# A change to a kernel

A Trainium2 kernel in raw Bass. Each change is traced through the code before it is run; then its result is given, and at the end why.

## The inputs

The reference program's inputs, by name, type and shape:

~~~text
L0_attn_x: float32 [16, 512, 128]
L0_attn_gate_w: float32 [8, 128]
L0_attn_q_w: float32 [128, 128]
L0_attn_k_w: float32 [8, 128, 128]
L0_attn_v_w: float32 [8, 128, 128]
L0_attn_fmq1_w: float32 [16, 16]
L0_attn_fmq2_w: float32 [16, 16]
L0_attn_fmk1_w: float32 [16, 16]
L0_attn_fmk2_w: float32 [16, 16]
L0_attn_norm_w: float32 [16]
L0_attn_o_w: float32 [128, 128]
L0_ffn_lin0_w: float32 [128, 128]
L0_ffn_lin0_b: float32 [128]
L0_ffn_swi1_w1: float32 [128, 128]
L0_ffn_swi1_b1: float32 [128]
L0_ffn_swi1_w2: float32 [128, 128]
L0_ffn_swi1_b2: float32 [128]
L0_ffn_gate_w: float32 [8, 128]
L0_ffn_exp_w1: float32 [8, 128, 128]
L0_ffn_exp_w3: float32 [8, 128, 128]
L0_ffn_exp_w2: float32 [8, 128, 128]
L0_ffn_sh_w1: float32 [128, 256]
L0_ffn_sh_w3: float32 [128, 256]
L0_ffn_sh_w2: float32 [256, 128]
L0_ffn_lin1_w: float32 [128, 128]
L0_ffn_lin1_b: float32 [128]
L0_ffn_swi2_w1: float32 [128, 128]
L0_ffn_swi2_b1: float32 [128]
L0_ffn_swi2_w2: float32 [128, 128]
L0_ffn_swi2_b2: float32 [128]
L0_c: float32 [16, 128]
L0_wmod: float32 [128, 768]
~~~

## The kernel

This version passes the check below. Parts that the changes do not touch are left out, as marked.

~~~python
from contextlib import ExitStack
import concourse.bass as bass
from concourse import mybir
ALU = mybir.AluOpType
ACT = mybir.ActivationFunctionType
AX = mybir.AxisListType
F32 = mybir.dt.float32
F32R = mybir.dt.float32r
BF16 = mybir.dt.bfloat16
U32 = mybir.dt.uint32
I32 = mybir.dt.int32
P = 128
D = 128
NB = 16
S = 512
NT = S // P
TILES = NB * NT
E = 8
TOPA = 2
TOPF = 4
CAP = 256
H = 8
DK = 16
ROW = 2 * D
KV = 3 * P
SUPER = (4, 4, 4, 4)
BLOCKS = tuple(-(-(NT * TOPA * n + E - 1) // 4) * 4 for n in SUPER)
NS = len(SUPER)
B0 = tuple(sum(SUPER[:s]) for s in range(NS + 1))
C0 = tuple(sum(BLOCKS[:s]) for s in range(NS + 1))
NBK = C0[NS]
PAIRS = NBK // 2
SH = 2
EPS = 1e-5
BIG = 1.0e4
LOW = -1.0e30
ZW = 1024
def bcast(ap, shape):
    return ap.to_broadcast(shape) if hasattr(ap, "to_broadcast") else ap.broadcast_to(shape)
def past(eng, semaphore, value):
    if not isinstance(value, int) or value > 0:
        eng.wait_ge(semaphore, value)
def adaln_block(nc, x, gate_wT, q_w, k_w, v_wT, fmT, norm_c, o_wT, lin0, lin0_b, s1w1, s1b1, s1w2, s1b2, fgateT,
                ew1, ew3, ew2, shw1, shw3, shw2, lin1, lin1_b, s2w1, s2b1, s2w2, s2b2, cT, wmod, out):
    ctx = ExitStack()
    with ctx:
        def sb(name, shape, dt=F32):
            return ctx.enter_context(nc.sbuf_tensor(name, shape, dt))
        def sem(name):
            return ctx.enter_context(nc.semaphore(name))
        hs = [nc.dram_tensor(f"routed_rows{s}", [BLOCKS[s] * P, ROW], F32, kind="Internal").ap() for s in range(NS)]
        orow = [nc.dram_tensor(f"attended_rows{s}", [BLOCKS[s] * P, D], F32, kind="Internal").ap() for s in range(NS)]
        cw = nc.dram_tensor("weight_rows", [NB, E * NT, P], F32, kind="Internal").ap()
        bank = [ctx.enter_context(nc.psum_tensor(f"bank{i}", [P, 512], F32)) for i in range(4)]
        wide = ctx.enter_context(nc.psum_tensor("wide", [P, 4, 512], F32))
        bank += [wide[:, i, :] for i in range(4)]
        PASSES = ((0, 0), (1, 0), (0, 1))
# ... lines 58 to 74 left out
        idxs = sb("idxs", [P, TILES, TOPA], U32)
# ... lines 76 to 81 left out
        def pb(name, shape, dt=F32):
            return pa.enter_context(nc.sbuf_tensor(name, shape, dt))
# ... lines 84 to 88 left out
        zero = ph.enter_context(nc.sbuf_tensor("zero", [P, 1, ZW], F32))
        sel127 = ph.enter_context(nc.sbuf_tensor("sel127", [P, P], F32))
        slot = ph.enter_context(nc.sbuf_tensor("slot", [P, NBK], F32))
        first = ph.enter_context(nc.sbuf_tensor("first", [P, NBK], F32))
        steps128 = ph.enter_context(nc.sbuf_tensor("steps128", [P, NT * max(SUPER)], F32))
        before = ph.enter_context(nc.sbuf_tensor("before", [P, E, E], F32))
        tri = ph.enter_context(nc.sbuf_tensor("tri", [P, P], BF16))
        ones = ph.enter_context(nc.sbuf_tensor("ones", [P, P], BF16))
        lg = ph.enter_context(nc.sbuf_tensor("lg", [P, TILES, E], F32))
        stats = ph.enter_context(nc.sbuf_tensor("stats", [P, TILES, 6], F32))
        mean = ph.enter_context(nc.sbuf_tensor("mean", [P, TILES], F32))
        rstd = ph.enter_context(nc.sbuf_tensor("rstd", [P, TILES], F32))
        q1T = ph.enter_context(nc.sbuf_tensor("q1T", [P, P], F32))
        q2T = ph.enter_context(nc.sbuf_tensor("q2T", [P, P], F32))
        kw_raw = ph.enter_context(nc.sbuf_tensor("kw_raw", [P, E, P], F32))
        q_raw = ph.enter_context(nc.sbuf_tensor("q_raw", [P, P], F32))
        fm = ph.enter_context(nc.sbuf_tensor("fm", [P, 4, P], F32))
        cT_s = ph.enter_context(nc.sbuf_tensor("cT_s", [P, NB], F32))
        wmod_s = ph.enter_context(nc.sbuf_tensor("wmod_s", [P, 6 * P], F32))
        normc = ph.enter_context(nc.sbuf_tensor("normc", [P, 1], F32))
        sgn = ph.enter_context(nc.sbuf_tensor("sgn", [P, NB], F32))
        xh = ph.enter_context(nc.sbuf_tensor("xh", [P, 2, NT, D], F32))
        hT = ph.enter_context(nc.sbuf_tensor("hT", [P, 2, S], F32))
        q1s = ph.enter_context(nc.sbuf_tensor("q1s", [P, 2, S], F32))
        qT = ph.enter_context(nc.sbuf_tensor("qT", [P, 2, S], F32))
        tw = [ph.enter_context(nc.sbuf_tensor(f"tw{i}", [P, TILES, E], F32)) for i in range(4)]
        ta = [ph.enter_context(nc.sbuf_tensor(f"ta{i}", [P, TILES], F32)) for i in range(3)]
        selp = ph.enter_context(nc.sbuf_tensor("selp", [P, TILES, E], F32))
        selb = ph.enter_context(nc.sbuf_tensor("selb", [P, TILES, E], BF16))
        counts = ph.enter_context(nc.sbuf_tensor("counts", [P, E, NT * max(SUPER)], F32))
        nblk = ph.enter_context(nc.sbuf_tensor("nblk", [P, E], F32))
        shift = ph.enter_context(nc.sbuf_tensor("shift", [P, E, E], F32))
        base = ph.enter_context(nc.sbuf_tensor("base", [P, E], F32))
        segend = ph.enter_context(nc.sbuf_tensor("segend", [P, max(SUPER), E], F32))
        segbeg = ph.enter_context(nc.sbuf_tensor("segbeg", [P, max(SUPER), E], F32))
        limit = ph.enter_context(nc.sbuf_tensor("limit", [P, max(SUPER), E], F32))
        within = ph.enter_context(nc.sbuf_tensor("within", [P, max(BLOCKS), max(SUPER) * E], F32))
        ends = ph.enter_context(nc.sbuf_tensor("ends", [P, NBK], F32))
        gap = ph.enter_context(nc.sbuf_tensor("gap", [P, NBK], F32))
        which = ph.enter_context(nc.sbuf_tensor("which", [P, NBK], F32))
        MASKS = 18 + 2 * NS
        NW0, NW1 = 7, 1 + 6 + 6 + 8
        PARTS = ((0, 1), (1, NS))
# ... lines 132 to 170 left out
        def scatter(pool, t, k):
            s = sum(t >= NT * b for b in B0[1:])
            pool.indirect_dma_start(hs[s], bass.IndirectOffsetOnAxis(idxs[:, t, k:k + 1], 0), hq[:, t, :], None,
                                    bounds_check=BLOCKS[s] * P - 1, oob_is_err=False).then_inc(s_scat[s], 16)
        def newton(dve, link, dev, var, y, t):
            link(dve.reciprocal(y, dev))
            link(dve.tensor_tensor(t, y, y, ALU.mult))
            link(dve.tensor_tensor(t, t, var, ALU.mult))
            link(dve.tensor_scalar(t, t, -0.5, 1.5, ALU.mult, ALU.add))
            link(dve.tensor_tensor(y, y, t, ALU.mult))
        def norm_stats(dve, link, var, t):
            link(dve.tensor_tensor(mean[:, :], stats[:, :, 1], stats[:, :, 4], ALU.add))
            link(dve.tensor_scalar(mean[:, :], mean[:, :], 0.5, None, ALU.mult))
            link(dve.tensor_tensor(t, stats[:, :, 1], stats[:, :, 4], ALU.subtract))
            link(dve.tensor_tensor(t, t, t, ALU.mult))
            link(dve.tensor_scalar(t, t, 0.25, EPS, ALU.mult, ALU.add))
            link(dve.tensor_tensor(var, stats[:, :, 2], stats[:, :, 5], ALU.add))
            link(dve.scalar_tensor_tensor(out=var, in0=var, scalar=1.0 / D, in1=t, op0=ALU.mult, op1=ALU.add))
        def pick(dve, link, left, first, t, m):
            n = left.shape[1]
            link(dve.tensor_reduce(m, left, AX.X, ALU.max))
            mb = m.unsqueeze(2).to_broadcast([P, n, E])
            link(dve.tensor_tensor(t, left, mb, ALU.is_equal))
            link(dve.tensor_tensor(t, t, eslot[:, :].unsqueeze(1).to_broadcast([P, n, E]), ALU.mult))
            link(dve.tensor_reduce(m, t, AX.X, ALU.max))
            link(dve.tensor_tensor(first, t, mb, ALU.is_equal))
        with nc.Block() as block:
            @block.sync
            def _(sp):
# ... lines 200 to 208 left out
                def zero_rows(s):
                    zr = BLOCKS[s] * ROW // ZW
                    sp.dma_start(hs[s].rearrange("(p r) w -> p (r w)", p=P)
                                 .rearrange("p (r w) -> p r w", w=ZW),
                                 zero[:, :, :].to_broadcast([P, zr, ZW])).then_inc(s_z[s], 16)
# ... lines 214 to 229 left out
                for s in range(NS):
                    sp.wait_ge(s_z[s], 16)
            def steps(eng, step, halfway=None, late=None):
                for i in range(2):
                    step(i, i, i)
# ... lines 235 to 249 left out
                def link(ins):
                    made[0] += 1
                    ins.then_inc(s_mask, 1)
                    pool.wait_ge(s_mask, made[0])
# ... lines 254 to 302 left out
            def _(act):
# ... lines 304 to 314 left out
                act.wait_ge(s_mods, 1)
                def step(i, u, at):
                    if at < NB:
                        act.wait_ge(s_xT, i + 1)
                        act.activation(hT[:, u, :], bank[0][:, :], ACT.Identity, bias=mods[:, 0, bass.ds(i, 1)],
                                       scale=mods[:, 1, bass.ds(i, 1)]).then_inc(s_hT, 1)
                    if at:
                        act.wait_ge(s_hb, i)
# ... lines 323 to 332 left out
                def split_weights():
                    act.wait_ge(s_w1, 16 * NW1)
                    for w, parts in ((w1s, w1p), (w3s, w3p), (w2s, w2p)):
                        act.activation(parts[:, 0, :, :], w[:, :, :], ACT.Copy).then_inc(s_wh, 1)
                steps(act, step, split_weights, lambda: act.wait_ge(s_wl, 3))
                for n, (s0, s1) in enumerate(PARTS):
                    tiles = slice(NT * B0[s0], NT * B0[s1])
# ... lines 340 to 342 left out
            def _(pe):
# ... lines 344 to 360 left out
                pe.wait_ge(s_mods, 1)
                def step(i, u, at):
                    if at < NB:
                        pe.wait_ge(s_xh, i + 1)
# ... lines 365 to 410 left out
            def _(dve):
                count = [0]
                def link(ins):
                    count[0] += 1
                    ins.then_inc(s_ch, 1)
                    dve.wait_ge(s_ch, count[0])
                def stats_of(n):
                    q = TILES // 4
                    dve.wait_ge(s_x[n], 16)
                    with dve.Fori(n * q // NT, (n + 1) * q // NT) as tt:
                        for i in range(NT):
                            dve.bn_stats(stats[:, NT * tt + i, :], x_all[:, NT * tt + i, :]).then_inc(s_ch, 1)
                    count[0] += q
# ... lines 424 to 448 left out
                def normalise(b, u):
                    past(dve, s_xT, b - 1)
                    for k in range(NT):
                        t = b * NT + k
                        ins = dve.tensor_scalar(xh[:, u, k, :], x_all[:, t, :], mean[:, bass.ds(t, 1)],
                                                rstd[:, bass.ds(t, 1)], ALU.subtract, ALU.mult)
                    ins.then_inc(s_xh, 1)
                def step(i, u, at):
                    if at < NB - 1:
                        normalise(i + 1, 1 - u)
                    if at:
                        dve.wait_ge(s_lgp, i)
                        dve.tensor_copy(lg[:, bass.ds((i - 1) * NT, NT), :],
                                        bank[1][:, 0:NT * E].rearrange("p (i e) -> p i e", e=E)).then_inc(s_lg, 1)
                    if at < NB:
                        dve.wait_ge(s_q1, i + 1)
                        past(dve, s_qb, i - 1)
                        dve.scalar_tensor_tensor(out=qT[:, u, :], in0=bank[3 + 2 * u][:, :], scalar=DK ** -0.5,
                                                 in1=q1s[:, u, :], op0=ALU.mult, op1=ALU.mult).then_inc(s_qf, 1)
# ... lines 468 to 565 left out
        def kept(name, shape, dt=F32):
            return pp.enter_context(nc.sbuf_tensor(name, shape, dt))
        gst = kept("gst", [P, 2, NT * TOPA, D])
        NV = NT * H + NT
        var = kept("var", [P, NV])
# ... lines 571 to 579 left out
        RT = 4 * NT
# ... lines 581 to 585 left out
        h_all = hq[:, :, D:ROW]
        s_os = [sem("attended_stored0"), sem("attended_stored1")]
        s_g = [sem("rows_gathered0"), sem("rows_gathered1")]
        s_gw = sem("rows_weighted")
        s_gs = sem("rows_summed")
        s_gq = sem("sums_squared")
        s_cc = sem("combine_chain")
        s_on = sem("heads_normalised")
        s_onT = sem("heads_turned")
        s_onc = sem("heads_copied")
        s_y = sem("projected")
        s_yc = sem("gated")
        s_yT = sem("gated_turned")
        s_x2 = sem("residual_added")
        s_ne = sem("norm_statistics")
        s_nv = sem("norm_variance")
# ... lines 602 to 604 left out
        s_fT = sem("ff_turned")
        s_fh = sem("ff_modulated")
        s_l0 = sem("ff_linear")
        s_l0c = sem("ff_linear_copied")
        s_w1 = sem("ff_gate_product")
        s_sg = sem("ff_gate")
        s_w2 = sem("ff_up_product")
        s_h2 = sem("ff_hidden")
        s_rl = sem("router_products")
        s_rlc = sem("router_copied")
        s_rk = sem("router_chain")
        s_x1 = sem("router_exponent")
        s_wt = sem("weights_turned")
        s_wc = sem("weights_copied")
        s_cw = sem("weights_spread")
        PERIOD, GATHER, CHAIN, ROUTE = 10, 19, 10, 33
        J1 = [C0[1] + 46 + PERIOD * b for b in range(NB)]
        assert all(J1[B0[s]] - GATHER >= C0[s + 1] + 3 for s in range(NS))
        def at(step, slot, batches=NB):
            b, rest = divmod(slot - step - J1[0], PERIOD)
            return b if rest == 0 and 0 <= b < batches else None
        def group(step, slot):
            b = at(step + 16, slot)
            return b // 4 if b is not None and b % 4 == 3 else None
        def halves_of(b):
            return gst[:, b % 2, :, :].rearrange("p (i s) d -> p i s d", s=TOPA)
        def post_pool(pool, slot):
            for k in range(NT * TOPA):
                b = at(k - GATHER, slot)
                if b is not None:
                    u, s = b % 2, sum(b >= x for x in B0[1:])
                    if k == 0:
                        for i in range(2):
                            pool.wait_ge(s_os[i], 16 * ((C0[s + 1] // 2 + 1 - i) // 2))
                        if b >= 2:
                            pool.wait_ge(s_onT, b - 1)
                    t = b * NT + k // TOPA
                    pool.indirect_dma_start(gst[:, u, k, :], None, orow[s],
                                            bass.IndirectOffsetOnAxis(idxs[:, t, k % TOPA:k % TOPA + 1], 0),
                                            bounds_check=BLOCKS[s] * P - 1, oob_is_err=False).then_inc(s_g[u], 16)
        def post_act(act, slot):
            for half in range(2):
                b = at(half - 11, slot)
                if b is not None:
                    act.wait_ge(s_g[b % 2], 16 * NT * TOPA * (b // 2 + 1))
                    for k in range(4 * half, 4 * half + 4):
                        ins = act.activation(gst[:, b % 2, k, :], gst[:, b % 2, k, :], ACT.Copy,
                                             scale=wslot[:, b * NT + k // TOPA, k % TOPA:k % TOPA + 1])
                    ins.then_inc(s_gw, 1)
            b = at(-8, slot)
            if b is not None:
                act.wait_ge(s_gs, b + 1)
                act.activation(halves_of(b)[:, :, 1, :], halves_of(b)[:, :, 0, :], ACT.Square).then_inc(s_gq, 1)
            b = at(0, slot)
            if b is not None:
                act.wait_ge(s_onT, b + 1)
                act.activation(jt[:, :], bank[3][:, :], ACT.Copy).then_inc(s_onc, 1)
            b = at(1, slot)
            if b is not None:
                act.wait_ge(s_y, b + 1)
                act.activation(jm[:, :], bank[3][:, :], ACT.Copy, scale=mods[:, 2, b:b + 1]).then_inc(s_yc, 1)
            b = at(8, slot)
            if b is not None:
                act.wait_ge(s_no, b + 1)
                if b:
                    act.wait_ge(s_h2, b)
                for i in range(NT):
                    ins = act.activation(js[:, i * D:(i + 1) * D], x_all[:, b * NT + i, :], ACT.Identity,
                                         bias=offset[:, i:i + 1], scale=inv[:, NT * H + i:NT * H + i + 1])
                ins.then_inc(s_fx, 1)
            b = at(9, slot)
            if b is not None:
                act.wait_ge(s_fT, b + 1)
                act.activation(jh[:, :], bank[3][:, :], ACT.Identity, bias=mods[:, 3, b:b + 1],
                               scale=mods[:, 4, b:b + 1]).then_inc(s_fh, 1)
            b = at(13, slot)
            if b is not None:
                act.wait_ge(s_l0, b + 1)
                act.activation(jm[:, :], bank[3][:, :], ACT.Identity, bias=bias[:, 0:1]).then_inc(s_l0c, 1)
            b = at(14, slot)
            if b is not None:
                act.wait_ge(s_w1, b + 1)
                act.activation(js[:, :], bank[3][:, :], ACT.Silu, bias=bias[:, 1:2]).then_inc(s_sg, 1)
            r = group(2, slot)
            if r is not None:
                act.wait_ge(s_rk, ROUTE * r + 2)
                act.activation(ex[:, :, :], ex[:, :, :], ACT.Exp).then_inc(s_x1, 1)
            r = group(12, slot)
            if r is not None:
                act.wait_ge(s_wt, r + 1)
                if r:
                    act.wait_ge(s_cw, 16 * r)
                act.activation(wrow[:, :, :], bank[3][0:E * NT, :].rearrange("q (b t) -> q b t", t=P),
                               ACT.Copy).then_inc(s_wc, 1)
        def post_pe(pe, slot):
            def turn_job(src):
                for i in range(NT):
                    mm = pe.transpose(bank[3][:, i * P:(i + 1) * P], src[:, i, :], ident[:, :])
                return mm
            def by_tile(src):
                return src[:, :].rearrange("p (i d) -> p i d", d=D)
            def product(w, src):
                return pe.matmul(bank[3][:, :], w, src, start=True, stop=True)
            b = at(0, slot)
            if b is not None:
                pe.wait_ge(s_on, b + 1)
                if b:
                    pe.wait_ge(s_fh, b)
                turn_job(halves_of(b)[:, :, 1, :]).then_inc(s_onT, 1)
            b = at(1, slot)
            if b is not None:
                pe.wait_ge(s_onc, b + 1)
                product(oT[:, :], jt[:, :]).then_inc(s_y, 1)
            b = at(2, slot)
            if b is not None:
                pe.wait_ge(s_yc, b + 1)
                turn_job(by_tile(jm)).then_inc(s_yT, 1)
            b = at(9, slot)
            if b is not None:
                pe.wait_ge(s_fx, b + 1)
                pe.wait_ge(s_x2, b + 1)
                if b:
                    pe.wait_ge(s_rlc, b)
                if b >= 5 and b % 4 == 1:
                    pe.wait_ge(s_wc, (b - 5) // 4 + 1)
                turn_job(by_tile(js)).then_inc(s_fT, 1)
            b = at(13, slot)
            if b is not None:
                pe.wait_ge(s_fh, b + 1)
                if b + 1 < NB:
                    pe.wait_ge(s_x2, b + 2)
                product(mat[:, 0, :], jh[:, :]).then_inc(s_l0, 1)
            b = at(14, slot)
            if b is not None:
                pe.wait_ge(s_l0c, b + 1)
                product(mat[:, 1, :], jm[:, :]).then_inc(s_w1, 1)
            b = at(15, slot)
            if b is not None:
                pe.wait_ge(s_sg, b + 1)
                product(mat[:, 2, :], jm[:, :]).then_inc(s_w2, 1)
            b = at(16, slot)
            if b is not None:
                pe.wait_ge(s_h2, b + 1)
                for i in range(NT):
                    mm = pe.matmul(bank[3][:, i * E:(i + 1) * E], h_all[:, b * NT + i, :], gF[:, :],
                                   start=True, stop=True)
                mm.then_inc(s_rl, 1)
            r = group(12, slot)
            if r is not None:
                pe.wait_ge(s_rk, ROUTE * (r + 1))
                pe.wait_ge(s_rlc, min(4 * r + 5, NB))
                for i in range(4):
                    mm = pe.transpose(bank[3][0:E * NT, i * P:(i + 1) * P],
                                      wq[:, i, :, :].rearrange("p e i -> p (e i)"), ident[:, :])
                mm.then_inc(s_wt, 1)
        def post_freed(dve, slot):
            b = at(2, slot)
            if b is not None:
                dve.wait_ge(s_yT, b + 1)
                xb = x_all[:, b * NT:(b + 1) * NT, :]
                dve.tensor_tensor(xb, bank[3][:, :].rearrange("p (i d) -> p i d", d=D), xb, ALU.add).then_inc(s_x2, 1)
            b = at(15, slot)
            if b is not None:
                dve.wait_ge(s_w2, b + 1)
                dve.scalar_tensor_tensor(out=h_all[:, b * NT:(b + 1) * NT, :],
                                         in0=bank[3][:, :].rearrange("p (i d) -> p i d", d=D),
                                         scalar=bias[:, 2:3], in1=js[:, :].rearrange("p (i d) -> p i d", d=D),
                                         op0=ALU.add, op1=ALU.mult).then_inc(s_h2, 1)
            b = at(16, slot)
            if b is not None:
                dve.wait_ge(s_rl, b + 1)
                dve.tensor_copy(logit[:, b % 4 * NT:(b % 4 + 1) * NT, :],
                                bank[3][:, 0:NT * E].rearrange("p (i e) -> p i e", e=E)).then_inc(s_rlc, 1)
                dve.wait_ge(s_rlc, b + 1)
        def post_dve(dve, slot):
            def invert(b, lo, hi):
                r = slice(0 if b < NB else NT * H, NV if b else NT * H)
                y, v, t = inv[:, r], var[:, r], tmp[:, r]
                def link(n, ins):
                    ins.then_inc(s_nc, 1)
                    dve.wait_ge(s_nc, CHAIN * b + n)
                for n in range(lo, hi):
                    if n == 1:
# ... lines 788 to 791 left out
                    elif n % 3 == 0:
                        link(n, dve.scalar_tensor_tensor(out=t, in0=t, scalar=-0.5, in1=v, op0=ALU.mult,
                                                         op1=ALU.mult))
                    else:
                        link(n, dve.scalar_tensor_tensor(out=y, in0=t, scalar=1.5, in1=y, op0=ALU.add,
                                                         op1=ALU.mult))
            def route(r, part):
# ... lines 799 to 801 left out
                def link(n, ins):
                    ins.then_inc(s_rk, 1)
                    dve.wait_ge(s_rk, ROUTE * r + n)
                if part == 1:
                    link(1, dve.tensor_reduce(m, logits, AX.X, ALU.max))
                    link(2, dve.tensor_tensor(ex[:, :, :], logits, mb, ALU.subtract))
                elif part < 10:
                    k, later = divmod(part - 2, 2)
                    src = logits if k == 0 else left[:, :, :]
                    n = 2 + 7 * k
                    if not later:
# ... lines 813 to 816 left out
                        link(n + 4, dve.tensor_reduce(m, equal[:, :, :], AX.X, ALU.max))
                    else:
                        link(n + 5, dve.tensor_tensor(one[:, :, :], equal[:, :, :], mb, ALU.is_equal))
                        if k == 0:
                            link(n + 6, dve.tensor_copy(picked[:, :, :], one[:, :, :]))
                        else:
                            link(n + 6, dve.tensor_tensor(picked[:, :, :], picked[:, :, :], one[:, :, :], ALU.add))
                        if k < TOPF - 1:
# ... lines 825 to 854 left out
            if b is not None:
                dve.wait_ge(s_x2, b + 1)
                for i in range(NT):
                    ins = dve.bn_stats(bst[:, i, :], x_all[:, b * NT + i, :])
# ... lines 859 to 887 left out
        def store_weights(sp, r):
            sp.wait_ge(s_wc, r + 1)
            sp.dma_start(cw[4 * r:4 * r + 4].rearrange("b q t -> q b t"), wrow[:, :, :]).then_inc(s_cw, 16)
        s_cb = [sem("weight_rows_loaded0"), sem("weight_rows_loaded1")]
        def rows_of(u, lo, hi):
            return hq[:, (u * E + lo) * NT:(u * E + hi) * NT, 0:D]
        def load_weights(sp, b):
            if b % 4 == 0:
                sp.wait_ge(s_cw, 16 * (b // 4 + 1))
            sp.dma_start(rows_of(b % 2, 0, E),
                         cw[b].unsqueeze(0).to_broadcast([P, E * NT, P])).then_inc(s_cb[b % 2], 16)
        ph = ExitStack()
        def tb(name, shape, dt=F32):
            return ph.enter_context(nc.sbuf_tensor(name, shape, dt))
        rows = tb("rows", [P, 3, 2, ROW])
        turned = tb("turned", [P, 3, 2, 2, P])
# ... lines 904 to 932 left out
        def here(g):
            return 0 <= g < PAIRS
        def is_block(n):
            return 0 <= n < NBK
        ITERATIONS = range(-6, NBK)
        with nc.Block() as block:
# ... lines 939 to 941 left out
                def scatters(n):
                    for s in range(1, NS):
                        lo, hi = NT * TOPA * B0[s], NT * TOPA * B0[s + 1]
                        begin, end = C0[s - 1] - 6, C0[s] - 14
                        while lo <= sent[0] < hi and (sent[0] - lo) * (end - begin) <= (n - begin) * (hi - lo):
                            if sent[0] == lo:
                                pool.wait_ge(s_z[s], 16)
                            scatter(pool, sent[0] // TOPA, sent[0] % TOPA)
                            sent[0] += 1
# ... lines 951 to 957 left out
            def _(sp):
                hv = [t.rearrange("(g a p) w -> g p a w", a=2, p=P) for t in hs]
                ov = [t.rearrange("(g a p) d -> g p a d", a=2, p=P) for t in orow]
                def part(g):
                    s = sum(2 * g >= c for c in C0[1:])
                    return s, g - C0[s] // 2
                def load(g):
                    s, i = part(g)
                    if i == 0:
                        sp.wait_ge(s_scat[s], 16 * NT * TOPA * SUPER[s])
                    if g >= 3:
                        sp.wait_ge(s_t, g - 2)
                    sp.dma_start(rows[:, g % 3, :, :], hv[s][i]).then_inc(s_ld[g % 3], 16)
                def store(g):
                    sp.wait_ge(s_oe, g + 1)
                    s, i = part(g)
                    sp.dma_start(ov[s][i], ob[:, g % 2, :, :]).then_inc(s_os[g % 2], 16)
                for g in range(3):
                    load(g)
# ... lines 977 to 984 left out
            def _(act):
                def keep_turned(g):
                    act.wait_ge(s_t, g + 1)
                    if g >= 3:
                        act.wait_ge(s_s, 2 * g - 4)
                        act.wait_ge(s_qm, 2 * g - 4)
                    act.activation(turned[:, g % 3, :, :, :].rearrange("p k a c -> p (k a c)"), bank[0][:, :],
                                   ACT.Copy).then_inc(s_te, 1)
                def keep_products(n):
                    act.wait_ge(s_kv, n + 1)
                    if n >= 2:
                        act.wait_ge(s_kf, n - 1)
                    act.activation(k1s[:, n % 2, :], bank[1][:, 0:P], ACT.Copy)
                    if n >= 6:
                        act.wait_ge(s_o, n - 5)
                    act.activation(vx[:, n % 6, :, 0:DK], bank[1][:, P:2 * P].rearrange("q (h d) -> q h d", d=DK),
                                   ACT.Copy).then_inc(s_ve, 1)
                def split_heads(g):
                    act.wait_ge(s_kt, g + 1)
                    if g >= 2:
                        act.wait_ge(s_s, 2 * g - 2)
                    for par in range(2):
                        ins = act.activation(kx[:, g % 2, par, :], bank[0][:, 0:2 * P], ACT.Copy,
                                             scale=parity[:, par:par + 1])
                    ins.then_inc(s_kx, 1)
                def mask_k(n):
                    act.wait_ge(s_kf, n + 1)
                    if n >= 4:
                        act.wait_ge(s_st, (n - 4) // 2 + 1)
                    act.activation(km[:, n % 4, :], kf[:, n % 4, :], ACT.Copy,
                                   scale=kmask[:, n:n + 1]).then_inc(s_km, 1)
                def keep_outputs(g):
                    act.wait_ge(s_o, 2 * g + 2)
                    if g:
                        act.wait_ge(s_ot, g)
                    act.activation(oTs[:, :], bank[2][:, 0:2 * P], ACT.Copy).then_inc(s_oc, 1)
                def output_rows(g):
                    act.wait_ge(s_ot, g + 1)
                    act.wait_ge(s_kt, min(g + 3, PAIRS))
                    if g >= 2:
                        act.wait_ge(s_os[g % 2], 16 * (g // 2))
                    act.activation(ob[:, g % 2, :, :].rearrange("p a d -> p (a d)"), bank[0][:, 2 * P:4 * P],
                                   ACT.Copy).then_inc(s_oe, 1)
                act.activation(js[:, 0:1], bias[:, 1:2], ACT.Silu)
                act.wait_ge(s_vz, 1)
                for n in ITERATIONS:
# ... lines 1031 to 1038 left out
                    if odd and here(h):
                        output_rows(h)
                    if odd and here(h + 2):
                        split_heads(h + 2)
                    if is_block(n + 4):
                        mask_k(n + 4)
            @block.tensor
            def _(pe):
# ... lines 1047 to 1060 left out
                def keys_values(n):
                    if n % 4 == 0:
                        pe.load(place, expert[0:1, n:n + 4])
                    w = pe.snap(place[n % 4], min_val=0, max_val=(E - 1) * KV)
                    pe.wait_ge(s_te, n // 2 + 1)
                    if n:
                        pe.wait_ge(s_kf, n)
                    pe.matmul(bank[1][:, 0:KV], turned[:, n // 2 % 3, 0, n % 2, :], kvw[:, bass.ds(w, KV)], start=True,
                              stop=True).then_inc(s_kv, 1)
                def turn_k(g):
                    pe.wait_ge(s_te, min(g + 2, PAIRS))
                    for n in (2 * g, 2 * g + 1):
                        pe.wait_ge(s_kf, n + 1)
                        mm = pe.transpose(bank[0][:, n % 2 * P:(n % 2 + 1) * P], kf[:, n % 4, :], ident[:, :])
                    mm.then_inc(s_kt, 1)
                def turn_outputs(g):
                    pe.wait_ge(s_oc, g + 1)
                    pe.wait_ge(s_te, min(g + 4, PAIRS))
                    for a in range(2):
                        mm = pe.transpose(bank[0][:, (2 + a) * P:(3 + a) * P], oTs[:, a * P:(a + 1) * P], ident[:, :])
                    mm.then_inc(s_ot, 1)
                def scores(n):
                    pe.wait_ge(s_kx, n // 2 + 1)
                    if n:
                        pe.wait_ge(s_a, n)
                    a = n % 2
                    for par in range(2):
                        for p in range(4):
                            r = slice(32 * p, 32 * p + 32)
                            mm = pe.matmul(wide[:, p, par * P:(par + 1) * P], kx[r, n // 2 % 2, par, a * P:(a + 1) * P],
                                           turned[r, n // 2 % 3, 1, a, :], start=True, stop=True)
                    mm.then_inc(s_s, 1)
                def states(g, n):
                    for step, semaphore in ((0, s_onc), (1, s_yc), (2, s_x2), (9, s_fh), (13, s_l0c), (14, s_sg),
                                            (15, s_h2), (16, s_rlc)):
                        for slot in (n - 2, n - 1):
                            b = at(step, slot)
                            if b is not None:
                                pe.wait_ge(semaphore, b + 1)
                    for slot in (n - 2, n - 1):
                        if group(12, slot) is not None:
                            pe.wait_ge(s_wc, group(12, slot) + 1)
                    for m in (2 * g, 2 * g + 1):
                        pe.wait_ge(s_km, m + 1)
                        pe.wait_ge(s_ve, m + 1)
                        mm = pe.matmul(bank[3][:, m % 2 * P:(m % 2 + 1) * P], km[:, m % 4, :], vx[:, m % 6, :, 0:DK],
                                       start=True, stop=True)
                    mm.then_inc(s_st, 1)
                def carried(n):
                    if n >= 2:
                        pe.wait_ge(s_oc, n // 2)
                    pe.wait_ge(s_sm, n)
                    pe.wait_ge(s_qm, n + 1)
                    pe.matmul(bank[2][:, n % 2 * P:(n % 2 + 1) * P], sm[:, (n + 3) % 4, :], qm[:, n % 4, :],
                              start=(n % 2 == 0), stop=True, skip_group_check=True)
                def attend(n):
                    pe.wait_ge(s_a, n + 1)
                    v = vx[:, n % 6, :, :].rearrange("q h c -> q (h c)")
                    for par in range(2):
                        for p in range(4):
                            mm = pe.matmul(bank[2][32 * p:32 * p + 32, n % 2 * P:(n % 2 + 1) * P],
                                           v[:, (4 * p + par) * DK:(4 * p + par + 2) * DK],
                                           att[:, n % 2, p, par * P:(par + 1) * P], start=False, stop=True,
                                           skip_group_check=True)
                    mm.then_inc(s_o, 1)
                for n in ITERATIONS:
                    h, odd = divmod(n, 2)
                    if is_block(n + 1):
                        scores(n + 1)
                    if is_block(n):
                        attend(n)
                    if not odd and here(h + 1):
                        states(h + 1, n)
                    if is_block(n + 5):
                        keys_values(n + 5)
                    if not odd and here(h + 3):
                        turn(h + 3)
                    if odd and here(h):
                        turn_outputs(h)
                    if odd and here(h + 2):
                        turn_k(h + 2)
                    if not odd and here(h + 1):
                        pe.wait_ge(s_sh, h + 2)
                    post_pe(pe, n)
# ... lines 1145 to 1147 left out
            def _(dve):
                def k_features(n):
                    dve.wait_ge(s_ve, n + 1)
                    if n >= 4:
                        dve.wait_ge(s_kt, (n - 4) // 2 + 1)
                        dve.wait_ge(s_km, n - 3)
                    dve.tensor_tensor(kf[:, n % 4, :], bank[1][:, 2 * P:3 * P], k1s[:, n % 2, :],
                                      ALU.mult).then_inc(s_kf, 1)
                def mask_scores(n):
                    dve.wait_ge(s_s, n + 1)
                    if n >= 2:
                        dve.wait_ge(s_o, n - 1)
                    dve.scalar_tensor_tensor(out=att[:, n % 2, :, :],
                                             in0=reach[:, :, :].rearrange("p a c -> p (a c)").unsqueeze(1)
                                             .to_broadcast([P, 4, 2 * P]),
                                             scalar=endrel[:, n:n + 1], in1=wide[:, :, 0:2 * P],
                                             op0=ALU.is_lt, op1=ALU.mult).then_inc(s_a, 1)
                def mask_states(g):
                    dve.wait_ge(s_st, g + 1)
                    if g:
                        dve.wait_ge(s_sm, 2 * g)
                    dve.tensor_tensor(sh[:, :, :], bank[3][:, 0:2 * P].rearrange("p (a c) -> p a c", c=P),
                                      headm[:, :].unsqueeze(1).to_broadcast([P, 2, P]), ALU.mult).then_inc(s_sh, 1)
                def sum_state(n):
                    dve.wait_ge(s_sh, n // 2 + 1)
                    dve.wait_ge(s_sm, n)
                    if n >= 4:
                        dve.wait_ge(s_o, n - 3)
                    dve.scalar_tensor_tensor(out=sm[:, n % 4, :], in0=sm[:, (n + 3) % 4, :], scalar=carry[:, n:n + 1],
                                             in1=sh[:, n % 2, :], op0=ALU.mult, op1=ALU.add).then_inc(s_sm, 1)
                def mask_q(n):
                    dve.wait_ge(s_te, n // 2 + 1)
                    if n >= 4:
                        dve.wait_ge(s_o, n - 3)
                    dve.scalar_tensor_tensor(out=qm[:, n % 4, :], in0=column[:, :], scalar=erel[:, n:n + 1],
                                             in1=turned[:, n // 2 % 3, 1, n % 2, :], op0=ALU.is_lt,
                                             op1=ALU.mult).then_inc(s_qm, 1)
                dve.wait_ge(s_scat[0], 16 * NT * TOPA * SUPER[0])
                dve.memset(sm[:, 3, :], 0.0)
                dve.memset(vx[:, :, :, :], 0.0).then_inc(s_vz, 1)
# ... lines 1188 to 1206 left out
        def hidden_parts(pool, b, u):
            pool.wait_ge(s_h2, b + 1)
            h = h_all[:, b * NT:(b + 1) * NT, :]
            high, low = (hp[:, u, k, :].rearrange("p (i d) -> p i d", d=D) for k in range(2))
            pool.tensor_copy(high, h)
            pool.drain()
            pool.tensor_tensor(low, h, high, ALU.subtract).then_inc(s_hl, 1)
        RING = 3
# ... lines 1215 to 1222 left out
        NU = E + SH
        UNITS = NB * NU
        BEHIND = 3
# ... lines 1226 to 1293 left out
                def down(k):
                    b, n = divmod(k, NU)
                    pe.wait_ge(s_el, k + 1)
                    if n == 0 and b:
                        pe.wait_ge(s_yk, b)
                    for wk, hk in PASSES:
                        mm = pe.matmul(bank[0][:, :], w2p[:, wk, n, :], epp[:, k % RING, hk, :],
                                       start=(n + wk + hk == 0), stop=(n == NU - 1 and hk == 1))
                    mm.then_inc(s_ey, 1)
# ... lines 1303 to 1357 left out
                def tail(b, n):
                    if n == T3 + 1:
                        dve.wait_ge(s_t3, b + 1)
                        dve.wait_ge(s_t2c, b + 1)
                        dve.scalar_tensor_tensor(out=t2[:, :], in0=bank[7][:, :], scalar=bias[:, 5:6], in1=tg[:, :],
                                                 op0=ALU.add, op1=ALU.mult).then_inc(s_t3c, 1)
                    elif n == T4 + 1:
                        dve.wait_ge(s_t5, b + 1)
                        if b >= 2:
                            dve.wait_ge(s_out[b % 2], 16 * (b // 2))
                        dve.tensor_tensor(fin[:, b % 2, :, :], bank[7][:, :].rearrange("p (i d) -> p i d", d=D),
                                          x_all[:, b * NT:(b + 1) * NT, :], ALU.add).then_inc(s_fin, 1)
# ... lines 1370 to 1389 left out
def kernel(**inputs):
# ... lines 1391 to 1396 left out
    laid = {
        "x": a["attn_x"], "gate_wT": t(a["attn_gate_w"]), "q_w": a["attn_q_w"], "k_w": a["attn_k_w"],
        "v_wT": t(a["attn_v_w"]),
        "fmT": np.stack([np.tile(t(a[f"attn_fm{n}_w"]), (8, 8)) for n in ("q1", "q2", "k1", "k2")]),
        "norm_c": col(np.tile(a["attn_norm_w"], 8)), "o_wT": t(a["attn_o_w"]),
# ... lines 1402 to 1410 left out
    for name, v in laid.items():
        arrays[f"in_{name}"] = np.ascontiguousarray(v)
        args[name] = nc.dram_tensor(f"in_{name}", v.shape, mybir.dt.from_np(v.dtype), kind="ExternalInput").ap()
    args["out"] = nc.dram_tensor("out_0", (NB, S, D), F32, kind="ExternalOutput").ap()
# ... lines 1415 to 1418 left out
~~~

## The check

Each version is built for the chip and then run in the instruction-level simulator with its race detector on. The run must end, and the outputs must be finite and agree with the reference within bounds. A version can fail by a data race, a semaphore race, a deadlock, NaN or inf, wrong values, a read of memory that it has not written, or a refusal by the build. The simulator fills memory that was never written with NaN and refuses most reads of bytes that still belong to an earlier tile. The race detector takes semaphore waits and drains, with what follows from them, as order. Queue order serves between TensorE's matmuls and transposes, except in the row-tile case below; on another engine it does not order a compute instruction's write after an earlier compute instruction's read, whatever the distance. It also counts as data races, when nothing orders them, two engines on one PSUM bank and 32-partition quadrant, reads included; two matmuls from different row tiles of one tiling mode into one bank and quadrant; and two Pool instructions in which different Q7 cores both read or both write the same 16 partitions, the cores being counted from each operand's start partition. A wait on an engine's compute instruction covers its earlier compute instructions. Most reads of SBUF or PSUM bytes last written under another tensor's name are refused, padding included.

## Change 1, to the kernel above

~~~diff
--- before.py
+++ after.py
@@ -617,31 +617,37 @@
         s_wt = sem("weights_turned")
         s_wc = sem("weights_copied")
         s_cw = sem("weights_spread")
-        PERIOD, GATHER, CHAIN, ROUTE = 10, 19, 10, 33
-        J1 = [C0[1] + 46 + PERIOD * b for b in range(NB)]
-        assert all(J1[B0[s]] - GATHER >= C0[s + 1] + 3 for s in range(NS))
+        CHAIN, ROUTE = 10, 33
+        J1 = [C0[1] + 22 + 10 * b for b in range(B0[3])]
+        J1 += [C0[4] + 32, C0[4] + 52, C0[4] + 72, C0[4] + 82, C0[4] + 92]
+        GATHER = {}
+        for b in range(NB):
+            gap = 1 if b < B0[3] else 2
+            for k in range(NT * TOPA):
+                GATHER.setdefault(J1[b] - 11 - gap * (NT * TOPA - k), []).append((b, k))
+        assert all(J1[B0[s]] - 19 >= C0[s + 1] + 3 for s in range(NS))
         def at(step, slot, batches=NB):
-            b, rest = divmod(slot - step - J1[0], PERIOD)
-            return b if rest == 0 and 0 <= b < batches else None
+            return J1.index(slot - step) if slot - step in J1[:batches] else None
+        def after(step, slot):
+            b = at(step, slot, NB + 1)
+            return b - 1 if b else None
         def group(step, slot):
-            b = at(step + 16, slot)
+            b = after(step + 6, slot)
             return b // 4 if b is not None and b % 4 == 3 else None
         def halves_of(b):
             return gst[:, b % 2, :, :].rearrange("p (i s) d -> p i s d", s=TOPA)
         def post_pool(pool, slot):
-            for k in range(NT * TOPA):
-                b = at(k - GATHER, slot)
-                if b is not None:
-                    u, s = b % 2, sum(b >= x for x in B0[1:])
-                    if k == 0:
-                        for i in range(2):
-                            pool.wait_ge(s_os[i], 16 * ((C0[s + 1] // 2 + 1 - i) // 2))
-                        if b >= 2:
-                            pool.wait_ge(s_onT, b - 1)
-                    t = b * NT + k // TOPA
-                    pool.indirect_dma_start(gst[:, u, k, :], None, orow[s],
-                                            bass.IndirectOffsetOnAxis(idxs[:, t, k % TOPA:k % TOPA + 1], 0),
-                                            bounds_check=BLOCKS[s] * P - 1, oob_is_err=False).then_inc(s_g[u], 16)
+            for b, k in GATHER.get(slot, ()):
+                u, s = b % 2, sum(b >= x for x in B0[1:])
+                if k == 0:
+                    for i in range(2):
+                        pool.wait_ge(s_os[i], 16 * ((C0[s + 1] // 2 + 1 - i) // 2))
+                    if b >= 2:
+                        pool.wait_ge(s_onT, b - 1)
+                t = b * NT + k // TOPA
+                pool.indirect_dma_start(gst[:, u, k, :], None, orow[s],
+                                        bass.IndirectOffsetOnAxis(idxs[:, t, k % TOPA:k % TOPA + 1], 0),
+                                        bounds_check=BLOCKS[s] * P - 1, oob_is_err=False).then_inc(s_g[u], 16)
         def post_act(act, slot):
             for half in range(2):
                 b = at(half - 11, slot)
@@ -663,7 +669,7 @@
             if b is not None:
                 act.wait_ge(s_y, b + 1)
                 act.activation(jm[:, :], bank[3][:, :], ACT.Copy, scale=mods[:, 2, b:b + 1]).then_inc(s_yc, 1)
-            b = at(8, slot)
+            b = after(-2, slot)
             if b is not None:
                 act.wait_ge(s_no, b + 1)
                 if b:
@@ -672,16 +678,16 @@
                     ins = act.activation(js[:, i * D:(i + 1) * D], x_all[:, b * NT + i, :], ACT.Identity,
                                          bias=offset[:, i:i + 1], scale=inv[:, NT * H + i:NT * H + i + 1])
                 ins.then_inc(s_fx, 1)
-            b = at(9, slot)
+            b = after(-1, slot)
             if b is not None:
                 act.wait_ge(s_fT, b + 1)
                 act.activation(jh[:, :], bank[3][:, :], ACT.Identity, bias=mods[:, 3, b:b + 1],
                                scale=mods[:, 4, b:b + 1]).then_inc(s_fh, 1)
-            b = at(13, slot)
+            b = after(3, slot)
             if b is not None:
                 act.wait_ge(s_l0, b + 1)
                 act.activation(jm[:, :], bank[3][:, :], ACT.Identity, bias=bias[:, 0:1]).then_inc(s_l0c, 1)
-            b = at(14, slot)
+            b = after(4, slot)
             if b is not None:
                 act.wait_ge(s_w1, b + 1)
                 act.activation(js[:, :], bank[3][:, :], ACT.Silu, bias=bias[:, 1:2]).then_inc(s_sg, 1)
@@ -719,7 +725,7 @@
             if b is not None:
                 pe.wait_ge(s_yc, b + 1)
                 turn_job(by_tile(jm)).then_inc(s_yT, 1)
-            b = at(9, slot)
+            b = after(-1, slot)
             if b is not None:
                 pe.wait_ge(s_fx, b + 1)
                 pe.wait_ge(s_x2, b + 1)
@@ -728,21 +734,21 @@
                 if b >= 5 and b % 4 == 1:
                     pe.wait_ge(s_wc, (b - 5) // 4 + 1)
                 turn_job(by_tile(js)).then_inc(s_fT, 1)
-            b = at(13, slot)
+            b = after(3, slot)
             if b is not None:
                 pe.wait_ge(s_fh, b + 1)
                 if b + 1 < NB:
                     pe.wait_ge(s_x2, b + 2)
                 product(mat[:, 0, :], jh[:, :]).then_inc(s_l0, 1)
-            b = at(14, slot)
+            b = after(4, slot)
             if b is not None:
                 pe.wait_ge(s_l0c, b + 1)
                 product(mat[:, 1, :], jm[:, :]).then_inc(s_w1, 1)
-            b = at(15, slot)
+            b = after(5, slot)
             if b is not None:
                 pe.wait_ge(s_sg, b + 1)
                 product(mat[:, 2, :], jm[:, :]).then_inc(s_w2, 1)
-            b = at(16, slot)
+            b = after(6, slot)
             if b is not None:
                 pe.wait_ge(s_h2, b + 1)
                 for i in range(NT):
@@ -763,14 +769,14 @@
                 dve.wait_ge(s_yT, b + 1)
                 xb = x_all[:, b * NT:(b + 1) * NT, :]
                 dve.tensor_tensor(xb, bank[3][:, :].rearrange("p (i d) -> p i d", d=D), xb, ALU.add).then_inc(s_x2, 1)
-            b = at(15, slot)
+            b = after(5, slot)
             if b is not None:
                 dve.wait_ge(s_w2, b + 1)
                 dve.scalar_tensor_tensor(out=h_all[:, b * NT:(b + 1) * NT, :],
                                          in0=bank[3][:, :].rearrange("p (i d) -> p i d", d=D),
                                          scalar=bias[:, 2:3], in1=js[:, :].rearrange("p (i d) -> p i d", d=D),
                                          op0=ALU.add, op1=ALU.mult).then_inc(s_h2, 1)
-            b = at(16, slot)
+            b = after(6, slot)
             if b is not None:
                 dve.wait_ge(s_rl, b + 1)
                 dve.tensor_copy(logit[:, b % 4 * NT:(b % 4 + 1) * NT, :],
@@ -1091,10 +1097,11 @@
                                            turned[r, n // 2 % 3, 1, a, :], start=True, stop=True)
                     mm.then_inc(s_s, 1)
                 def states(g, n):
-                    for step, semaphore in ((0, s_onc), (1, s_yc), (2, s_x2), (9, s_fh), (13, s_l0c), (14, s_sg),
-                                            (15, s_h2), (16, s_rlc)):
+                    for of, step, semaphore in ((at, 0, s_onc), (at, 1, s_yc), (at, 2, s_x2), (after, -1, s_fh),
+                                                (after, 3, s_l0c), (after, 4, s_sg), (after, 5, s_h2),
+                                                (after, 6, s_rlc)):
                         for slot in (n - 2, n - 1):
-                            b = at(step, slot)
+                            b = of(step, slot)
                             if b is not None:
                                 pe.wait_ge(semaphore, b + 1)
                     for slot in (n - 2, n - 1):
~~~

### Trace

1. Hunks in diff order.
 - Constants: `PERIOD` and the integer `GATHER` go. `J1` becomes a list of 17 slots, and `GATHER` becomes a dict from slot to (b, k). `at` looks slots up in `J1`; `after(step, slot)` gives b-1 for the b found with 17 entries; `group` is built on `after(step + 6)`.
 - `post_pool`: the same gathers into `gst`, the same waits on `s_os` and `s_onT`, and the same `s_g` increments, now taken from the dict.
 - `post_act`: steps 8, 9, 13, 14 become `after` -2, -1, 3, 4 (`js`, `jh`, `jm`, bank 3).
 - `post_pe`: steps 9, 13, 14, 15, 16 become `after` -1, 3, 4, 5, 6 (bank 3).
 - `post_freed`: steps 15, 16 become `after` 5, 6 (`s_h2`, `s_rlc`).
 - `states`: the guard list for bank 3 gets the same mapping.

2. Numbers. Each `BLOCKS` entry is ceil((4·2·4 + 7)/4)·4 = 40, so `C0` = 0, 40, 80, 120, 160, `NBK` = 160 and `B0` = 0, 4, 8, 12, 16. `J1[b]` = 62 + 10b for b = 0..11 (62 to 172), then 192, 212, 232, 242, 252. The old list was 86 + 10b. The assertion gives 62-19 = 43 ≥ 43, 102-19 = 83 ≥ 83, 142-19 = 123 ≥ 123 and 192-19 = 173 ≥ 163, so the build passes it.

3. Can a gather run before its rows are stored, or overwrite `gst` too early? For b < 12 the slots are `J1[b]` - 19 + k, as before. For b = 12 they are 165, 167, ..., 179; for b = 13, 185 to 199; for b = 14, 205 to 219; for b = 15, 215 to 229. With k = 0 each first waits on `s_os` for the whole part (for s = 3, 16·40 on each semaphore). It also waits `pool.wait_ge(s_onT, b - 1)`. For b = 15 that is 14, the turn of batch 13 at slot 212, before 215. For b = 14 it is 13, batch 12 at 192. Batches 14 and 15 interleave on Pool but use different `gst` halves and different `s_g[u]`. The act wait for b = 14 is at 221, after its last gather at 219. These waits close the question.

4. Does Pool, blocked at slot 43 until part 0 is stored, starve the scatters? Part 2's scatters run from n = 34 to 65 and are first needed by loads near block 80. Part 1's are done by n = 26. Pair 19's `output_rows` falls at n = 39 and needs no later scatter. The window `begin, end = C0[s - 1] - 6, C0[s] - 14` settles it.

5. `hq` is both the scatter source and, as `h_all`, the target of the gate product. Batch 8's write comes at `J1[9]` + 5 = 157. Its gathered rows passed through loads that waited `s_scat[s]` for every scatter of that part. Ordered.

6. The first trips of the second stage. For b = 0, `after(-2)` is slot 72 - 2 = 70 = `J1[0]` + 8, the old step 8. Likewise -1, 3, 4, 5, 6 equal 9, 13, 14, 15, 16 while the spacing is 10. So every relation among batches 0 to 10 is a pure shift by 24 slots, an even number, which keeps the parity of each slot. The list in `states` follows the same functions.

7. Where the spacing changes, a batch's second stage moves with `J1[b+1]`. Batch 11 has its turn `after(-1)` at 191 and its router product `after(6)` at 198. Batch 12 has the turn at 211 and the product at 218. Batch 13's product is at 238, batch 14's at 248, batch 15's at 258. The statistics and the chain in `post_dve` are partly left out. The printed `r = slice(0 if b < NB else NT * H, ...)` accepts b = 16, which fits the seventeenth entry.

8. `group(12, slot)` is `after(18)`, so the weight transposes for group r run at `J1[4r+4]` + 18. That gives 120 for r = 0, 160 for r = 1, 210 for r = 2 and 270 for r = 3. The PE body there has `pe.wait_ge(s_rlc, min(4 * r + 5, NB))`. Are these counts reachable at those slots?
 - r = 0 wants 5, which is batch 4's copy. Its product is at `J1[5]` + 6 = 118, before 120. Met.
 - r = 1 wants 9, which is batch 8's copy, at `J1[9]` + 6 = 158, before 160. Met.
 - r = 2 wants 13, which is batch 12's copy. Its product is at `J1[13]` + 6 = 218, after 210.
 - r = 3 wants 16, which is batch 15's copy, at 258, before 270.

9. Follow r = 2. The printed increment of `s_rlc` is the `tensor_copy` in `post_freed`, one per batch, behind `dve.wait_ge(s_rl, b + 1)`. For b = 12 it needs `s_rl` ≥ 13. That count comes from PE's own `mm.then_inc(s_rl, 1)` at `after(6)`, slot 218. PE sits at slot 210 in the wait for `s_rlc` ≥ 13, and its stream is in program order, so slot 218 is never issued. In the earlier schedule the transposes stood at `J1[12]` + 18 and batch 12's product at `J1[12]` + 16, so the count was available. The new 20-slot spacing between batches 12 and 13 turns the two round. The wait cannot be met.

10. Could another increment lift `s_rlc` to 13? Batches 0 to 11 give 12 by slot 198. The left-out parts of `post_dve` are not shown adding to it, and the exact thresholds b + 1 elsewhere leave no room for extra counts. Once PE stops, ACT stops at slot 210 on `act.wait_ge(s_wt, 3)`, and DVE at latest on batch 12's later products.

11. Remaining place: the turn of batch 12 at 211 writes bank 3 after the transposes at 210. The guard on `s_wc` is only for `b % 4 == 1`, so batch 12 has none. ACT does batch 12's `s_fx` before the `wrow` copy within slot 210, so `s_fx` does not cover that copy. This would be an unordered access to bank 3, but PE never gets past the wait in front of it.

12. Weighing. The circular wait at PE slot 210 holds on every schedule and comes before the possible bank 3 race at 211. Slots up to then repeat the old relations or are closed by waits. The forecast is a hang: PE waits for a router copy that depends on its own later matmul.

Verdict before the run: it deadlocks (chance of passing: 3 in 100).

### Result

The version deadlocked.

~~~text
DeadlockException: Deadlock detected!
simulate(): machine quiescent with 32 timeline(s) still parked — deadlock:
  core 0 I-16626: parked on SemWait { wait: SyncWait { sync_type: semaphore, id: 207, ant_name: Some("expert_gate"), wait_mode: sem_ge_imm, wait_value: Some(52), wait_reg: None }, receive_overhead_ns: 35 }
  core 0 I-16928: parked on SemWait { wait: SyncWait { sync_type: semaphore, id: 222, ant_name: Some("result_ready"), wait_mode: sem_ge_imm, wait_value: Some(5), wait_reg: None }, receive_overhead_ns: 0 }
  core 0 I-17729: parked on SemWait { wait: SyncWait { sync_type: semaphore, id: 175, ant_name: Some("router_copied"), wait_mode: sem_ge_imm, wait_value: Some(13), wait_reg: None }, receive_overhead_ns: 29 }
[cut]
~~~

## Trying a fix

Step 9 found it: `router_copied` is `s_rlc`, and 13 is `min(4 * r + 5, NB)` for r = 2, from the 20-slot spacing. The message is cut. The waits must follow slots: twelve copies before 210, and `s_wc` before the 211 turn (step 11).

~~~diff
--- before.py
+++ after.py
@@ -732,6 +732,5 @@
                 if b:
                     pe.wait_ge(s_rlc, b)
-                if b >= 5 and b % 4 == 1:
-                    pe.wait_ge(s_wc, (b - 5) // 4 + 1)
+                past(pe, s_wc, sum(j + 18 < slot for j in J1[4::4]))
                 turn_job(by_tile(js)).then_inc(s_fT, 1)
             b = after(3, slot)
@@ -759,5 +758,5 @@
             if r is not None:
                 pe.wait_ge(s_rk, ROUTE * (r + 1))
-                pe.wait_ge(s_rlc, min(4 * r + 5, NB))
+                pe.wait_ge(s_rlc, sum(j + 6 < slot for j in J1[1:]))
                 for i in range(4):
                     mm = pe.transpose(bank[3][0:E * NT, i * P:(i + 1) * P],
~~~

The `s_rlc` counts become 5, 9, 12 and 16, each from products PE has already issued; 12 covers bank 3's last reader before slot 210. The `s_wc` count is 1 from slot 121, 2 from 161 and 3 from 211, so batch 12's turn follows ACT's `wrow` copy, which needs nothing from PE after 210. The remaining risk lies in left-out DVE and SP steps that may assume ten-slot spacing, hidden so far by the stop. A pass is likelier than not. Chance of passing: 75 in 100.

The patched version passed the check.

The pass confirms that slot 210 is no longer a circular wait, and that the spacing assumptions in left-out lines hold in the simulator; the patched version was not run on a chip. The patch cures the fault and gives up none of the new spacing. For r = 0, 1 and 3 the `s_rlc` counts are unchanged. The `s_wc` hunk was not tested alone; at most turns its wait repeats one already met. The claim that ACT's `wrow` copy needs nothing from PE after 210 rests partly on left-out lines, among them those behind `s_no`.

## Why change 1 failed

A wait on an engine may count only events whose own chain does not run through a later instruction of that engine. `s_rlc` rises in `post_freed` after `s_rl`, which PE posts itself. Before the change the closed formula was safe, because the transposes came at `J1[12]` + 18 and batch 12's product at `J1[12]` + 16.

The rule comes from the code. The Trainium skill's overview gives each engine its own instruction stream, and its hang page names an unsatisfiable semaphore wait as a cause, so a chip would hang too (not run).

The trace in hindsight. Steps 8 and 9 decided it. Step 10's places where ACT and DVE stop rest on left-out lines: `ITERATIONS` ends at 159, so slot 210 is driven by code that is not printed, and the excerpt also shows "expert_gate" parked. Step 11's second fault, batch 12's turn at 211 without `s_wc`, was not run. The patched version does not have it, since its `s_wc` count is 3 there (120, 160 and 210 lie below 211).

To carry over. When a uniform schedule becomes a table with uneven gaps, recompute every semaphore count that was a closed formula in the batch number, and check that every instruction of the waiting engine on which the last count depends, directly or through other engines, is issued before the wait.
